# A change to a kernel

A Trainium2 kernel in raw Bass. Each change is traced through the code before it is run; then its result is given, and at the end why.

## The inputs

From the reference program:

~~~python
kernel_name = 'mk_adj_ffn_d1_adj_r2_6eced2'
~~~

The reference program's inputs, by name, type and shape:

~~~text
x: float32 [2048, 512]
adj: float32 [2048, 2048]
L0_ffn_shared_w1: float32 [1024, 512]
L0_ffn_shared_w2: float32 [512, 1024]
L0_ffn_expert_w1: float32 [8, 1024, 512]
L0_ffn_expert_w2: float32 [8, 512, 1024]
L0_ffn_router_w: float32 [8, 512]
L0_ffn_ln_gamma: float32 [512]
L0_ffn_ln_beta: float32 [512]
~~~

## The kernel

This version passes the check below. Parts that the changes do not touch are left out, as marked.

~~~python
from contextlib import ExitStack
import concourse.bass as bass
from concourse import mybir
ALU = mybir.AluOpType
ACT = mybir.ActivationFunctionType
F32 = mybir.dt.float32
F16 = mybir.dt.float16
BF16 = mybir.dt.bfloat16
I32 = mybir.dt.int32
AX_X = mybir.AxisListType.X
ds = bass.ds
P = 128
N = 2048
D = 512
F = 1024
E = 8
UNITS = E + 1
NT = N // P
DB = D // P
FB = F // P
EPS = 1e-5
QMIN = 1e-5
Z_GROUPS = [(0, 8, (0, 1, 2, 3, 4, 5, 6, 7)), (8, 4, (0, 1, 2, 3)), (12, 4, (4, 5, 0, 1))]
Y_GROUPS = [(0, 6), (6, 6), (12, 4)]
G0_COLS = Z_GROUPS[0][1] * P
REST = N - G0_COLS
UNROLL = 4
A_SCALE = 256.0
U_SCALE = 16.0
CHUNK = 1024
CHUNKS = UNITS * F * D // (P * CHUNK)
ROUNDS = 4
ROUND_STEPS = 2 * NT // ROUNDS
EARLY = 6
EARLY0 = CHUNKS - ROUNDS * EARLY
MACROS = 12
STEPS = len(Y_GROUPS) * NT // MACROS
CH = CHUNKS // MACROS
KINDS = CH + 1
ROUTED_TILES = N // P + E - 1
TILES = NT + ROUTED_TILES
BASE_W = D + 1
PAD = N
def build(nc, x, adj, adj_t, w1, w2, router_t, gamma, beta, out):
    with ExitStack() as ctx:
        def sb(name, shape, dt):
            return ctx.enter_context(nc.sbuf_tensor(name, shape, dt))
        def sem(name):
            return ctx.enter_context(nc.semaphore(name))
        x1_dram = nc.dram_tensor("x1_scratch", [N, D], F32, kind="Internal").ap()
        h_dram = nc.dram_tensor("h_scratch", [N + P, 2 * D], F16, kind="Internal").ap()
        base_dram = nc.dram_tensor("base_scratch", [N + P, BASE_W], F32, kind="Internal").ap()
        s2_dram = nc.dram_tensor("s2_scratch", [UNITS, D], F32, kind="Internal").ap()
        list_dram = nc.dram_tensor("list_scratch", [P * ROUTED_TILES, 1], I32, kind="Internal").ap()
# ... lines 55 to 58 left out
        s_hi = region[:, o:o + NT * REST]; o += NT * REST
        s_lo = region[:, o:o + NT * REST]; o += NT * REST
        u_hi = region[:, o:o + NT * D]; o += NT * D
        u_lo = region[:, o:o + NT * D]; o += NT * D
        a_in = region[:, o:o + 4 * 2 * N].bitcast(F32).rearrange("p (b n) -> p b n", b=4); o += 8 * N
        t_in = region[:, o:o + 2 * 2 * N].bitcast(F32).rearrange("p (b n) -> p b n", b=2)
# ... lines 65 to 67 left out
        xhat = zreg[:, :].bitcast(F32).rearrange("p (t d) -> p t d", t=NT)
# ... lines 69 to 76 left out
        HL = Y_GROUPS[0][1] * P
        hl_z = work[:, 0:4 * G0_COLS].rearrange("p (b h n) -> p b h n", b=2, h=2)
        hl = work[:, 0:4 * HL].rearrange("p (b h n) -> p b h n", b=2, h=2)
        at = work[:, 4 * HL:8 * HL].bitcast(F32).rearrange("p (b n) -> p b n", b=2)
# ... lines 81 to 88 left out
        xb = sb("xb", [P, 2, D], F32)
        hb = sb("hb", [P, 2, 2 * D], F16)
# ... lines 91 to 97 left out
        stb = sb("stb", [P, 2, 6], F32)
        mvb = sb("mvb", [P, 2, 2], F32)
        rb = sb("rb", [P, 2, 2], F32)
# ... lines 101 to 113 left out
        def late(shape, dt=F32):
            n = 1
            for v in shape:
                n *= v
            words = n if dt != F16 else n // 2
            v = zf[:, taken[0]:taken[0] + words]
            taken[0] += words
            v = v.bitcast(dt) if dt != F32 else v
            return v.rearrange("p (a b) -> p a b", a=shape[0]) if len(shape) == 2 else v
# ... lines 123 to 147 left out
        bank = [ctx.enter_context(nc.psum_tensor(f"bank{i}", [P, 512], F32)) for i in range(8)]
# ... lines 149 to 154 left out
        x_in = [sem("x_in0"), sem("x_in1")]
        small_in = sem("small_in")
        a_loaded = [sem(f"a_loaded{i}") for i in range(4)]
        t_loaded = [sem(f"t_loaded{i}") for i in range(2)]
        consts = sem("consts")
        const0 = sem("const0")
        tri_ok = sem("tri_ok")
        xh_seq = sem("xh_seq")
        xv_ok = sem("xv_ok")
        xr_ok = sem("xr_ok")
        sum_ok = sem("sum_ok")
        shi_ok = sem("shi_ok")
        slo_ok = sem("slo_ok")
        deg_seq = sem("deg_seq")
        deg_ok = sem("deg_ok")
        deg_root = sem("deg_root")
        u_ok = sem("u_ok")
        p1_step = sem("p1_step")
        z_acc = sem("z_acc")
        zhi_ok = sem("zhi_ok")
        zlo_ok = sem("zlo_ok")
        at_loaded = [sem("at_loaded0"), sem("at_loaded1")]
        athi_ok = sem("athi_ok")
        atlo_ok = sem("atlo_ok")
        p2_step = sem("p2_step")
# ... lines 180 to 189 left out
        ln_seq = sem("ln_seq")
        ln_var = sem("ln_var")
# ... lines 192 to 195 left out
        hhi_ok = sem("hhi_ok")
        hlo_ok = sem("hlo_ok")
# ... lines 198 to 231 left out
        pool_waits = sem("pool_waits")
        dve_waits = sem("dve_waits")
        idx_ok = [sem("idx_ok_h"), sem("idx_ok_base"), sem("idx_ok_out")]
        gate_ok = sem("gate_ok")
# ... lines 236 to 239 left out
        x_t = x.rearrange("(t p) d -> p t d", p=P)
# ... lines 241 to 243 left out
        DEG = 3
        XOPS = 3 * UNROLL + 1
        LN_OPS = 3
        WOPS1, WOPS2 = 5, 4
        WOPS = CH * WOPS1 + WOPS2
        EARLY_OPS = EARLY * WOPS2
        EARLY_CHUNKS = ROUNDS * EARLY
        def slot_count(n, b):
            return (n - b) * 8
        def early(rnd, s):
            return EARLY * rnd + s, 2, EARLY0 + EARLY * rnd + s
        def later(m, s):
            return (EARLY_CHUNKS + KINDS * m + s,) + ((1, CH * m + s) if s < CH else (2, m))
        block = ctx.enter_context(nc.Block())
        @block.sync
        def _(sp):
            sp.dma_start(xhat[:, 0:UNROLL, :], x_t[:, 0:UNROLL, :]).then_inc(x_in[0], 16)
            def load_a(j, s, first):
                if not first:
                    sp.wait_ge(slo_ok, j - 3)
                sp.dma_start(a_in[:, s, :], adj_j[ds(j, 1), :, :].rearrange("a p n -> (a p) n")).then_inc(a_loaded[s], 16)
                if not (first and s < 2):
                    sp.wait_ge(sum_ok, j - 1)
                sp.dma_start(t_in[:, s % 2, :], adjt_j[ds(j, 1), :, :].rearrange("a p n -> (a p) n")
                             ).then_inc(t_loaded[s % 2], 16)
            load_a(0, 0, True)
            sp.dma_start(xhat[:, UNROLL:NT, :], x_t[:, UNROLL:NT, :]).then_inc(x_in[1], 16)
            for s in range(1, UNROLL):
                load_a(s, s, True)
            with sp.Fori(1, NT // UNROLL) as i:
                for s in range(UNROLL):
                    load_a(UNROLL * i + s, s, False)
            sp.dma_start(gb[:, 0, :], gamma.rearrange("(a d) -> a d", a=1).to_broadcast([P, D])).then_inc(small_in, 16)
            sp.dma_start(gb[:, 1, :], beta.rearrange("(a d) -> a d", a=1).to_broadcast([P, D])).then_inc(small_in, 16)
            sp.dma_start(rt[:, :, :], router_t.rearrange("(b p) e -> p b e", p=P)).then_inc(small_in, 16)
            def load_w(chunk, b, first):
                q, kind, c = chunk
                if not first:
                    sp.wait_ge(tern_ok, q - 1)
# ... lines 283 to 290 left out
            with sp.Fori(1, ROUNDS) as rnd:
                for s in range(EARLY):
                    load_w(early(rnd, s), s % 2, False)
            def macro(g, m, first):
                c0, nc_ = Y_GROUPS[g][0] * P, Y_GROUPS[g][1] * P
                for s in range(STEPS):
                    if not (first and s < 2):
                        sp.wait_ge(atlo_ok, STEPS * m + s - 1)
                    j = STEPS * (m - g * NT // STEPS) + s
                    sp.dma_start(at[:, s % 2, 0:nc_],
                                 adjt_j[ds(j, 1), :, c0:c0 + nc_].rearrange("a p n -> (a p) n")
                                 ).then_inc(at_loaded[s % 2], 16)
                    load_w(later(m, s), s % 2, False)
            sp.wait_ge(z_acc, 1)
            for g in range(3):
                m0 = g * NT // STEPS
                macro(g, m0, g == 0)
                if g == 0:
                    sp.wait_ge(z_acc, 3)
                    sp.dma_start(xg_r[:, :, :], x_t[:, 0:12, :]).then_inc(xg_in[0], 16)
                with sp.Fori(m0 + 1, m0 + NT // STEPS) as m:
                    macro(g, m, False)
# ... lines 313 to 319 left out
            def load_shared(n, b):
                sp.dma_start(hrow[:, b, :], h_dram[ds(n * P, P), :]).then_inc(hrow_in[b], 16)
            def load_base(n, b):
                sp.dma_start(s2bc[:, b, :], s2_dram[0:1, :].to_broadcast([P, D])).then_inc(s2_in[b], 16)
                sp.dma_start(base_t[:, b, 0:D], x1_dram[ds(n * P, P), :]).then_inc(base_in[b], 16)
# ... lines 325 to 332 left out
            def shared_loads(i, last=False):
                for b in range(2):
                    if not (last and b):
                        sp.wait_ge(tr2_ok, 2 * i + b)
                        load_shared(2 * i + b + 1, 1 - b)
                    sp.wait_ge(y_stored[b], 16 * i)
                    load_base(2 * i + b, b)
# ... lines 340 to 358 left out
        def _(pool):
            def pool_wait(s, value):
                pool.wait_ge(s, value)
                pool.sem_inc(pool_waits, 1)
            nc.gpsimd.memset(ident[:], 0.0).then_inc(const0, 1)
            nc.gpsimd.memset(ident2[:], 0.0).then_inc(const0, 1)
            nc.gpsimd.memset(ones[:], 1.0).then_inc(const0, 1)
            pool.wait_ge(const0, 3)
            nc.gpsimd.affine_select(out=ident[:], in_=ident[:], compare_op=ALU.not_equal, fill=1.0, base=0,
                                    pattern=[[-1, P]], channel_multiplier=1).then_inc(consts, 1)
            nc.gpsimd.affine_select(out=ident2[:], in_=ident2[:], compare_op=ALU.not_equal, fill=2.0 * A_SCALE,
                                    base=0, pattern=[[-1, P]], channel_multiplier=1).then_inc(consts, 1)
            nc.gpsimd.affine_select(out=tri[:], in_=ones[:], compare_op=ALU.is_gt, fill=0.0, base=0,
                                    pattern=[[1, P]], channel_multiplier=-1).then_inc(consts, 1)
            nc.gpsimd.iota(tok[:, :], pattern=[[P, NT]], base=0, channel_multiplier=1).then_inc(consts, 1)
            nc.gpsimd.iota(padl[:, :], pattern=[[0, ROUTED_TILES]], base=PAD, channel_multiplier=1).then_inc(consts, 1)
            nc.gpsimd.iota(tn[:, :], pattern=[[1, ROUTED_TILES]], base=0, channel_multiplier=0,
                           allow_small_or_imprecise_dtypes=True).then_inc(consts, 1)
            nc.gpsimd.memset(unit[:, 0:NT], 0).then_inc(consts, 1)
            nc.gpsimd.memset(power[:, :], -0.5).then_inc(consts, 1)
            pool.wait_ge(consts, 8)
            def x_root(batch):
                pool.wait_ge(xv_ok, batch + 1)
                nc.gpsimd.tensor_tensor(r4[:, 1, :], r4[:, 0, :], power[:, :], ALU.pow).then_inc(xr_ok, 1)
            def round_roots(i, last):
                for s in range(UNROLL):
                    pool.wait_ge(deg_ok, UNROLL * i + s + 1)
                    nc.gpsimd.tensor_tensor(dv[:, s % 2, 3:4], dv[:, s % 2, 2:3], power[:, 0:1],
                                            ALU.pow).then_inc(deg_root, 1)
                if not last:
                    x_root(i + 1)
            x_root(0)
            with pool.Fori(0, NT // UNROLL - 1) as i:
                round_roots(i, False)
            round_roots(NT // UNROLL - 1, True)
            pool.dma_start(list_dram.rearrange("(p n) a -> p (n a)", p=P), padl[:, :]).then_inc(pads_stored, 16)
            def norm_pair(t):
                for b in range(2):
                    pool.dma_start(xb[:, b, :], x1_dram[ds((t + b) * P, P), :]).then_inc(xb_in[b], 16)
                for r in range(2):
                    for b in range(2):
                        pool.wait_ge(ln_var, 2 * t + 2 * r + b + 1)
                        nc.gpsimd.tensor_tensor(rb[:, b, 1:2], rb[:, b, 0:1], power[:, 0:1], ALU.pow).then_inc(ln_root, 1)
                for b in range(2):
                    pool.wait_ge(ln_normed, t + b + 1)
                    nc.gpsimd.tensor_tensor(xb[:, b, :], xb[:, b, :], gb[:, 0, :], ALU.mult).then_inc(h_seq, 1)
                    pool.wait_ge(h_seq, t + b + 1)
                    nc.gpsimd.tensor_tensor(xb[:, b, :], xb[:, b, :], gb[:, 1, :], ALU.add).then_inc(h_ok, 1)
                for b in range(2):
                    pool_wait(hlo_ok, t + b + 1)
                    pool.dma_start(h_dram[ds((t + b) * P, P), :], hb[:, b, :]).then_inc(h_stored[b], 16)
            pool.wait_ge(small_in, 48)
            for g in range(2):
                pool.wait_ge(x1_stored, 16 * (g + 1))
                with pool.Fori(3 * g, 3 * g + 3) as i:
# ... lines 414 to 417 left out
            for b in range(2):
                pool.wait_ge(h_stored[b], 16 * NT // 2)
            pool.wait_ge(hlo_ok, NT)
            nc.gpsimd.memset(zero_row, 0.0).then_inc(zero_ok, 1)
            pool.wait_ge(zero_ok, 1)
            pool.dma_start(h_dram[N:N + P, :], zero_row[:, 0:D].bitcast(F16)).then_inc(pads_stored, 16)
# ... lines 424 to 426 left out
            for t in range(NT):
                pool.indirect_dma_start(
                    out=list_dram, out_offset=bass.IndirectOffsetOnAxis(ap=ri[:, 3, t:t + 1], axis=0),
                    in_=tok[:, t:t + 1], in_offset=None).then_inc(scat, 16)
            pool.wait_ge(list_in, 16)
            pool.wait_ge(gate_stored, 16)
            for b in range(2):
                pool.wait_ge(y_stored[b], 16 * NT // 2)
            def tokens(n, b, use):
                at_ = idx[:, 2 * use + b:2 * use + b + 1]
                nc.gpsimd.tensor_copy(at_, lst[:, ds(n - NT, 1)]).then_inc(idx_ok[use], 1)
                pool_wait(idx_ok[use], n - NT + 1)
                return bass.IndirectOffsetOnAxis(ap=at_, axis=0)
            def gather_h(n, b):
                pool.indirect_dma_start(out=hrow[:, b, :], out_offset=None, in_=h_dram,
                                        in_offset=tokens(n, b, 0)).then_inc(hrow_got[b], 16)
            def gather_base(n, b):
                pool.indirect_dma_start(out=base_t[:, b, :], out_offset=None, in_=base_dram,
                                        in_offset=tokens(n, b, 1)).then_inc(base_got[b], 16)
            def scatter(n, b):
                pool_wait(y_ok, n + 1)
                pool.indirect_dma_start(out=out, out_offset=tokens(n, b, 2), in_=o_t[:, b, :], in_offset=None,
                                        bounds_check=N - 1, oob_is_err=False).then_inc(out_stored[b], 16)
            def turn(n, b):
                pool_wait(tr2_ok, n + 2)
                gather_h(n + 3, 1 - b)
                scatter(n, b)
                gather_base(n + 2, b)
            for b in range(2):
                gather_h(NT + b, b)
                gather_base(NT + b, b)
            pool_wait(tr2_ok, NT + 1)
            gather_h(NT + 2, 0)
            with pool.Fori(0, (ROUTED_TILES - 3) // 2) as i:
# ... lines 461 to 469 left out
        def _(act):
            def split_s(j, b, first):
                act.wait_ge(sum_ok, j + 1)
                if not (first and j < 2):
                    act.wait_ge(p1_step, j - 1)
                    act.wait_ge(deg_ok, j - 1)
                nc.scalar.activation(hl_z[:, b % 2, 0, :], a_in[:, b, 0:G0_COLS], ACT.Copy, scale=A_SCALE,
                                     accum_out=rs[:, b % 2, 0:1]).then_inc(shi_ok, 1)
                nc.scalar.activation(s_hi[:, ds(j * REST, REST)], a_in[:, b, G0_COLS:N], ACT.Copy, scale=A_SCALE,
                                     accum_out=rs[:, b % 2, 1:2]).then_inc(shi_ok, 1)
            for s in range(UNROLL):
                split_s(s, s, True)
            with act.Fori(1, NT // UNROLL) as i:
                for s in range(UNROLL):
                    split_s(UNROLL * i + s, s, False)
            def z_high(g):
                t0, count, banks = Z_GROUPS[g]
                act.wait_ge(z_acc, g + 1)
                for k in range(count):
                    nc.scalar.activation(z_hi[:, t0 + k, :], acc[banks[k]], ACT.Copy,
                                         scale=dinvz[:, t0 + k:t0 + k + 1]).then_inc(zhi_ok, 1)
            def sums(chunk, b, first):
                q, kind, c = chunk
                act.wait_ge(raw_loaded[b], 8 * (q - b) + 16)
                if not first:
                    act.wait_ge(tr_ok, q - 1)
                for a in range(2):
                    ins = nc.scalar.activation(tern[:, b, a * D:(a + 1) * D], raw[:, b, a * D:(a + 1) * D], ACT.Abs,
                                               accum_out=asum[:, b, a:a + 1])
                    ins.then_inc(abs_ok, 1)
            def store_w(chunk, b):
                q, kind, c = chunk
                act.wait_ge(tr_ok, q + 1)
                dst = w1t if kind == 1 else w2t
                nc.scalar.activation(dst[:, ds(c * CHUNK, CHUNK)], pst[b], ACT.Copy).then_inc(wt_ok, 1)
            act.wait_ge(dinvz_ok, 1)
            z_high(0)
            def early_round(rnd, first):
                for s in range(EARLY):
                    sums(early(rnd, s), s % 2, first and s < 2)
                    if not (first and s < 2):
                        store_w(early(rnd, s - 2) if s >= 2 else early(rnd - 1, s - 2 + EARLY), s % 2)
            early_round(0, True)
            early_round(1, False)
            z_high(1)
            early_round(2, False)
            early_round(3, False)
            z_high(2)
            def macro(g, m, first, norm_t=None):
                nc_ = Y_GROUPS[g][1] * P
                for s in range(STEPS):
                    b = s % 2
                    J = STEPS * m + s
                    act.wait_ge(at_loaded[b], 16 * (2 * m + s // 2 + 1))
                    if not (first and s < 2):
                        act.wait_ge(p2_step, J - 1)
                    nc.scalar.activation(hl[:, b, 0, 0:nc_], at[:, b, 0:nc_], ACT.Copy,
                                         scale=A_SCALE).then_inc(athi_ok, 1)
                    sums(later(m, s), b, False)
                    if isinstance(m, int) and m == 8 and s == 2:
                        act.wait_ge(x1_stored, 32)
                    if s >= 2:
                        store_w(later(m, s - 2), b)
                    elif first:
                        store_w(early(ROUNDS - 1, s - 2 + EARLY), b)
                    else:
                        store_w(later(m - 1, s - 2 + KINDS), b)
                    if s == STEPS - 1 and norm_t is not None:
                        for e in range(2):
                            h_high(norm_t + e, e)
            def h_high(t, b):
                act.wait_ge(h_ok, t + 1)
                if not (isinstance(t, int) and t < 2):
                    act.wait_ge(h_stored[b], slot_count(t, b))
                nc.scalar.activation(hb[:, b, 0:D], xb[:, b, :], ACT.Copy).then_inc(hhi_ok, 1)
            def store_x1(g, xg):
                t0, count = Y_GROUPS[g]
                act.wait_ge(x1_ok, t0 + count)
                act.dma_start(x1_t[:, t0:t0 + count, :], xg).then_inc(x1_stored, 16)
            macro(0, 0, True)
            with act.Fori(1, 4) as m:
                macro(0, m, False)
            store_x1(0, xg_r[:, 0:6, :])
            macro(1, 4, False)
            with act.Fori(5, 8) as m:
                macro(1, m, False, 2 * m - 10)
            store_x1(1, xg_r[:, 6:12, :])
            macro(2, 8, False)
            with act.Fori(9, 12) as m:
                macro(2, m, False, 2 * m - 12)
            for s in range(2):
                store_w(later(MACROS - 1, KINDS - 2 + s), s)
            store_x1(2, xg_z)
            def columns(n, b, lead):
                act.wait_ge(tr2_ok, n + 1)
                if lead >= 2:
                    act.wait_ge(m1_ok, n - 1)
                nc.scalar.activation(ht[:, b, :], ps_ht, ACT.Copy).then_inc(ht_ok, 1)
            def tile(n, b, lead):
                for half in range(2):
                    act.wait_ge(pre_ok, 2 * n + half + 1)
                    if lead >= 1:
                        act.wait_ge(h1lo_ok, 2 * n + half - 1)
                    cols = slice(half * 512, half * 512 + 512)
                    nc.scalar.activation(h1[:, cols], pre[:, cols], ACT.Silu).then_inc(h1_ok, 1)
                    if lead >= 2:
                        act.wait_ge(m2_ok, n - 1)
                    act.wait_ge(h1_ok, 2 * n + half + 1)
                    nc.scalar.activation(h1hl[:, b, 0, cols], h1[:, cols], ACT.Copy, scale=U_SCALE).then_inc(h1hi_ok, 1)
            def shared_store(n, b):
                act.wait_ge(y_ok, n + 1)
                act.dma_start(base_dram[ds(n * P, P), 0:D], base_t[:, b, 0:D]).then_inc(y_stored[b], 16)
# ... lines 582 to 619 left out
        def _(dve):
            def chained(ins, s, value):
                ins.then_inc(s, 1)
                dve.wait_ge(s, value)
            dve.wait_ge(consts, 8)
            def x_stats(batch, s):
                t = UNROLL * batch + s
                chained(nc.vector.bn_stats(st4[:, s, :], xhat[:, ds(t, 1), :].rearrange("p a d -> p (a d)")),
                        xh_seq, XOPS * batch + 2 * s + 1)
                dve.sem_inc(dve_waits, 1)
                nc.vector.bn_aggr(mv4[:, s, :], st4[:, s, :]).then_inc(xh_seq, 1)
            def x_normed(batch):
                dve.wait_ge(xh_seq, XOPS * batch + 2 * UNROLL)
                nc.vector.tensor_scalar(r4[:, 0, :], mv4[:, :, 1], EPS, None, ALU.add).then_inc(xv_ok, 1)
                dve.wait_ge(xr_ok, batch + 1)
                chained(nc.vector.tensor_scalar(r4[:, 2, :], r4[:, 1, :], U_SCALE, None, ALU.mult),
                        xh_seq, XOPS * batch + 2 * UNROLL + 1)
                for s in range(UNROLL):
                    xs = xhat[:, ds(UNROLL * batch + s, 1), :].rearrange("p a d -> p (a d)")
                    nc.vector.tensor_scalar(xs, xs, mv4[:, s, 0:1], r4[:, 2, s:s + 1],
                                            ALU.subtract, ALU.mult).then_inc(xh_seq, 1)
            def sum_s(i, s):
                j = UNROLL * i + s
                dve.wait_ge(a_loaded[s], 16 * i + 16)
                dve.wait_ge(t_loaded[s % 2], 32 * i + 16 * (s // 2) + 16)
                nc.vector.tensor_tensor(a_in[:, s, :], a_in[:, s, :], t_in[:, s % 2, :], ALU.add).then_inc(sum_ok, 1)
            def finish(i, s):
                j = UNROLL * i + s
                b = s % 2
                raw_deg, deg, safe, root = [dv[:, b, k:k + 1] for k in range(4)]
                n = [0]
                def step(ins):
                    n[0] += 1
                    chained(ins, deg_seq, DEG * j + n[0])
                dve.wait_ge(shi_ok, 2 * j + 2)
                step(nc.vector.tensor_tensor(raw_deg, rs[:, b, 0:1], rs[:, b, 1:2], ALU.add))
                step(nc.vector.tensor_scalar(deg, raw_deg, 0.5 / A_SCALE, 1.0, ALU.mult, ALU.add))
                nc.vector.tensor_scalar(safe, deg, 1e-30, None, ALU.max).then_inc(deg_ok, 1)
                nc.vector.scalar_tensor_tensor(out=hl_z[:, b, 1, :], in0=a_in[:, s, 0:G0_COLS], scalar=A_SCALE,
                                               in1=hl_z[:, b, 0, :], op0=ALU.mult, op1=ALU.subtract)
                nc.vector.scalar_tensor_tensor(out=s_lo[:, ds(j * REST, REST)], in0=a_in[:, s, G0_COLS:N],
                                               scalar=A_SCALE, in1=s_hi[:, ds(j * REST, REST)], op0=ALU.mult,
                                               op1=ALU.subtract).then_inc(slo_ok, 1)
                dve.wait_ge(deg_root, j + 1)
                step(nc.vector.scalar_tensor_tensor(out=dinv[:, ds(j, 1)], in0=deg, scalar=0.0, in1=root,
                                                    op0=ALU.is_gt, op1=ALU.mult))
                dve.wait_ge(xh_seq, XOPS * i + XOPS)
                xj = xhat[:, ds(j, 1), :].rearrange("p a d -> p (a d)")
                chained(nc.vector.tensor_scalar(u_hi[:, ds(j * D, D)], xj, dinv[:, ds(j, 1)], None, ALU.mult), u_ok, 2 * j + 1)
                nc.vector.scalar_tensor_tensor(out=u_lo[:, ds(j * D, D)], in0=xj, scalar=dinv[:, ds(j, 1)],
                                               in1=u_hi[:, ds(j * D, D)], op0=ALU.mult,
                                               op1=ALU.subtract).then_inc(u_ok, 1)
            def stream_round(i, last):
                for s in range(UNROLL):
                    if s < UNROLL - 1:
                        sum_s(i, s + 1)
                    elif not last:
                        sum_s(i + 1, 0)
                    if not last:
                        x_stats(i + 1, s)
                    finish(i, s)
                if not last:
                    x_normed(i + 1)
            dve.wait_ge(x_in[0], 16)
            for s in range(UNROLL):
                x_stats(0, s)
            x_normed(0)
            sum_s(0, 0)
            dve.wait_ge(x_in[1], 16)
            with dve.Fori(0, NT // UNROLL - 1) as i:
                stream_round(i, False)
            stream_round(NT // UNROLL - 1, True)
            nc.vector.tensor_scalar(dinvz[:, :], dinv[:, :], 0.5 / A_SCALE, None, ALU.mult).then_inc(dinvz_ok, 1)
            def z_low(g):
                t0, count, banks = Z_GROUPS[g]
                dve.wait_ge(z_acc, g + 1)
                for k in range(count):
                    dve.wait_ge(zhi_ok, t0 + k + 1)
                    nc.vector.scalar_tensor_tensor(out=z_lo[:, t0 + k, :], in0=acc[banks[k]],
                                                   scalar=dinvz[:, t0 + k:t0 + k + 1], in1=z_hi[:, t0 + k, :],
                                                   op0=ALU.mult, op1=ALU.subtract).then_inc(zlo_ok, 1)
            def ternary(chunk, b, base, done):
                q, kind, c = chunk
                n = [done]
                def step(ins):
                    n[0] += 1
                    chained(ins, w_seq, base + n[0])
                dve.wait_ge(abs_ok, 2 * q + 2)
                if kind == 1:
                    k, width, scale = 2, D, s1[:, ds(2 * c, 2)]
                    step(nc.vector.tensor_scalar(scale, asum[:, b, 0:2], 1.0 / width, QMIN, ALU.mult, ALU.max))
                else:
                    k, width, scale = 1, F, s2[:, ds(c, 1)]
                    step(nc.vector.tensor_scalar(thr[:, b, 0, 1:2], asum[:, b, 0:1], asum[:, b, 1:2], None, ALU.add))
                    step(nc.vector.tensor_scalar(scale, thr[:, b, 0, 1:2], 1.0 / width, QMIN, ALU.mult, ALU.max))
                nc.vector.tensor_scalar(thr[:, b, 0, 0:k], scale, 0.5, None, ALU.mult)
                step(nc.vector.tensor_scalar(thr[:, b, 1, 0:k], scale, -0.5, None, ALU.mult))
                for a in range(k):
                    cols = slice(a * width, (a + 1) * width)
                    step(nc.vector.tensor_scalar(tern[:, b, cols], raw[:, b, cols], thr[:, b, 1, a:a + 1], None, ALU.is_lt))
                for a in range(k):
                    cols = slice(a * width, (a + 1) * width)
                    ins = nc.vector.scalar_tensor_tensor(out=tern[:, b, cols], in0=raw[:, b, cols],
                                                         scalar=thr[:, b, 0, a:a + 1], in1=tern[:, b, cols],
                                                         op0=ALU.is_gt, op1=ALU.subtract)
                    if a == k - 1:
                        ins.then_inc(tern_ok, 1)
                    else:
                        step(ins)
                return n[0]
            def early_round(rnd):
                done = 0
                for s in range(EARLY):
                    done = ternary(early(rnd, s), s % 2, EARLY_OPS * rnd, done)
# ... lines 734 to 740 left out
            def norm_part(part, t, b):
                x1b, base = xb[:, b, :], 5 * (t - b)
                mean, var = mvb[:, b, 0:1], mvb[:, b, 1:2]
                if part == 0:
                    dve.wait_ge(xb_in[b], slot_count(t, b) + 16)
                    base = base + 2 * b
                if part in (1, 2):
                    dve.wait_ge(ln_root, 2 * (t - b) + 2 * (part - 1) + b + 1)
                    ins = nc.vector.tensor_scalar(x1b, x1b, mean, rb[:, b, 1:2], ALU.subtract, ALU.mult)
                    if part == 2:
                        ins.then_inc(ln_normed, 1)
                    else:
                        base = base + 4 + 3 * b + 1
                        chained(ins, ln_seq, base)
                if part in (0, 1):
                    chained(nc.vector.bn_stats(stb[:, b, :], x1b), ln_seq, base + 1)
                    dve.sem_inc(dve_waits, 1)
                    chained(nc.vector.bn_aggr(mvb[:, b, :], stb[:, b, :]), ln_seq, base + 2)
                    nc.vector.tensor_scalar(rb[:, b, 0:1], var, EPS, None, ALU.add).then_inc(ln_var, 1)
                if part == 3:
                    dve.wait_ge(hhi_ok, t + 1)
                    nc.vector.tensor_tensor(hb[:, b, D:2 * D], x1b, hb[:, b, 0:D], ALU.subtract).then_inc(hlo_ok, 1)
            def norm_parts(part, t):
                for b in range(2):
                    norm_part(part, t + b, b)
            def macro(g, m, norm_t=None):
                nc_ = Y_GROUPS[g][1] * P
                done = 0
                for s in range(STEPS):
                    b = s % 2
                    dve.wait_ge(athi_ok, STEPS * m + s + 1)
                    nc.vector.scalar_tensor_tensor(out=hl[:, b, 1, 0:nc_], in0=at[:, b, 0:nc_], scalar=A_SCALE,
                                                   in1=hl[:, b, 0, 0:nc_], op0=ALU.mult,
                                                   op1=ALU.subtract).then_inc(atlo_ok, 1)
                    done = ternary(later(m, s), b, ROUNDS * EARLY_OPS + WOPS * m, done)
                    if norm_t is not None:
                        norm_parts(s, norm_t)
            def x1_of_group(g, xg):
                t0, count = Y_GROUPS[g]
                dve.wait_ge(xg_in[g // 2], 16)
                dve.wait_ge(p2_step, NT * (g + 1))
                for k in range(count):
                    nc.vector.scalar_tensor_tensor(out=xg[:, k, :], in0=acc[k], scalar=1.0 / (A_SCALE * U_SCALE),
                                                   in1=xg[:, k, :], op0=ALU.mult, op1=ALU.add).then_inc(x1_ok, 1)
            macro(0, 0)
            with dve.Fori(1, 4) as m:
                macro(0, m)
            x1_of_group(0, xg_r[:, 0:6, :])
            macro(1, 4)
            with dve.Fori(5, 8) as m:
                macro(1, m, 2 * m - 10)
            x1_of_group(1, xg_r[:, 6:12, :])
            macro(2, 8)
            with dve.Fori(9, 12) as m:
                macro(2, m, 2 * m - 12)
            x1_of_group(2, xg_z)
            r_n = [0]
            def rstep(ins):
                r_n[0] += 1
                chained(ins, r_seq, r_n[0])
# ... lines 801 to 806 left out
            LO = 4
            def tile(n, b, shared, lead, u):
                for half in range(2):
                    dve.wait_ge(m1_ok, n + 1)
                    if lead >= 1:
                        dve.wait_ge(h1_ok, 2 * n + half - 1)
                    nc.vector.tensor_tensor(
                        pre[:, half * 512:(half + 1) * 512].rearrange("p (f t) -> p f t", f=4),
                        ps_h[b][half][:, :].rearrange("p (f t) -> p f t", f=4),
                        s1[:, ds(u * FB + half * 4, 4)].rearrange("p (f a) -> p f a", a=1).to_broadcast([P, 4, P]),
                        ALU.mult).then_inc(pre_ok, 1)
                if shared:
                    route(n, b)
                for half in range(2):
                    dve.wait_ge(h1hi_ok, 2 * n + half + 1)
                    cols = slice(half * 512, half * 512 + 512)
                    nc.vector.scalar_tensor_tensor(out=h1hl[:, b, 1, cols], in0=h1[:, cols], scalar=U_SCALE,
                                                   in1=h1hl[:, b, 0, cols], op0=ALU.mult,
                                                   op1=ALU.subtract).then_inc(h1lo_ok, 1)
            def route(n, b):
                k = [0]
                def step(ins):
                    k[0] += 1
                    chained(ins, l_seq, LO * n + k[0])
# ... lines 831 to 835 left out
                step(nc.vector.tensor_reduce(mx[:, ds(n, 1)], row(lg), AX_X, ALU.max))
                nc.vector.tensor_scalar(row(hot), row(lg), mx[:, ds(n, 1)], None, ALU.is_equal).then_inc(l_ok, 1)
            def output(n, b, shared, lead):
                dve.wait_ge(m2_ok, n + 1)
                dve.wait_ge(s2_in[b], slot_count(n, b) + 16)
                if shared:
                    dve.wait_ge(base_in[b], slot_count(n, b) + 16)
                else:
                    dve.wait_ge(base_got[b], slot_count(n - NT, b) + 16)
                    if lead >= 2:
                        dve.wait_ge(out_stored[b], slot_count(n - NT, b))
                chained(nc.vector.scalar_tensor_tensor(out=s2bc[:, b, :], in0=ps_y[b][:, :], scalar=1.0 / U_SCALE,
                                                       in1=s2bc[:, b, :], op0=ALU.mult, op1=ALU.mult), y_seq, n + 1)
                if shared:
                    nc.vector.tensor_tensor(base_t[:, b, 0:D], base_t[:, b, 0:D], s2bc[:, b, :],
                                            ALU.add).then_inc(y_ok, 1)
                else:
                    nc.vector.scalar_tensor_tensor(out=o_t[:, b, :], in0=s2bc[:, b, :], scalar=base_t[:, b, D:D + 1],
                                                   in1=base_t[:, b, 0:D], op0=ALU.mult, op1=ALU.add).then_inc(y_ok, 1)
            tile(0, 0, True, 0, 0)
            norm_parts(0, 12)
            tile(1, 1, True, 1, 0)
            norm_parts(1, 12)
            output(0, 0, True, 0)
            norm_parts(2, 12)
            tile(2, 0, True, 2, 0)
            norm_parts(3, 12)
            output(1, 1, True, 1)
            tile(3, 1, True, 2, 0)
            norm_parts(0, 14)
            output(2, 0, True, 2)
            norm_parts(1, 14)
            tile(4, 0, True, 2, 0)
            norm_parts(2, 14)
            output(3, 1, True, 2)
            tile(5, 1, True, 2, 0)
            norm_parts(3, 14)
            output(4, 0, True, 2)
            with dve.Fori(3, NT // 2) as i:
                tile(2 * i, 0, True, 2, 0)
                output(2 * i - 1, 1, True, 2)
                tile(2 * i + 1, 1, True, 2, 0)
                output(2 * i, 0, True, 2)
            q = [0]
            def rs_(ins):
                q[0] += 1
                chained(ins, rt_seq, q[0])
# ... lines 883 to 888 left out
            nc.vector.tensor_tensor(lg[:, :, :], lg[:, :, :],
                                    mx.rearrange("p (t a) -> p t a", a=1).to_broadcast([P, NT, E]),
                                    ALU.subtract).then_inc(l_ok, 1)
            output(NT - 1, 1, True, 2)
            dve.wait_ge(cnt_ok, 1)
# ... lines 894 to 930 left out
            def load_unit(n):
                return dve.value_load(unit[0:1, ds(n, 1)], min_val=0, max_val=UNITS - 1)
# ... lines 933 to 948 left out
        def _(pe):
            def parts(dst, a_hi, a_lo, b_hi, b_lo, start):
                nc.tensor.matmul(dst, a_hi, b_hi, start=start, stop=False, skip_group_check=True)
                nc.tensor.matmul(dst, a_hi, b_lo, start=False, stop=False, skip_group_check=True)
                return nc.tensor.matmul(dst, a_lo, b_hi, start=False, stop=False, skip_group_check=True)
            def block_j(j, s, start):
                pe.wait_ge(u_ok, 2 * j + 2)
                for k in range(Z_GROUPS[0][1]):
                    c = slice(k * P, (k + 1) * P)
                    last = parts(acc[k], hl_z[:, s % 2, 0, c], hl_z[:, s % 2, 1, c], u_hi[:, ds(j * D, D)],
                                 u_lo[:, ds(j * D, D)], start)
                last.then_inc(p1_step, 1)
            pe.wait_ge(consts, 8)
            for s in range(UNROLL):
                block_j(s, s, s == 0)
# ... lines 964 to 966 left out
            def add_identity(g, u, start):
                t0, count, banks = Z_GROUPS[g]
                for k in range(count):
                    t = t0 + k
                    last = nc.tensor.matmul(acc[banks[k]], ident2[:, :], u[:, t * D:(t + 1) * D], start=start,
                                            stop=False, skip_group_check=True)
                return last
            def turn_w(chunk, b, first):
                q, kind, c = chunk
                pe.wait_ge(tern_ok, q + 1)
                if not first:
                    pe.wait_ge(wt_ok, q - 1)
                for k in range(8):
                    dst = (k % 4) * 2 + k // 4 if kind == 1 else k
                    last = nc.tensor.transpose(pst[b][:, dst * P:(dst + 1) * P], tern[:, b, k * P:(k + 1) * P], ident[:, :])
                last.then_inc(tr_ok, 1)
            add_identity(0, u_hi, False)
            add_identity(0, u_lo, False).then_inc(z_acc, 1)
            def early_round(g, rnd, first):
                t0, count, banks = Z_GROUPS[g]
                for k8 in range(ROUND_STEPS):
                    j = ROUND_STEPS * (rnd - 2 * (g - 1)) + k8
                    for k in range(count):
                        a0 = j * REST + ((t0 + k) * P - G0_COLS)
                        parts(acc[banks[k]], s_hi[:, ds(a0, P)], s_lo[:, ds(a0, P)], u_hi[:, ds(j * D, D)],
                              u_lo[:, ds(j * D, D)], False)
                    if k8 < EARLY and not (first and k8 == 0):
                        turn_w(early(rnd, k8 - 1) if k8 else early(rnd - 1, EARLY - 1), (k8 - 1) % 2, first and k8 <= 2)
            pe.wait_ge(zlo_ok, 8)
            add_identity(1, u_hi, True)
            early_round(1, 0, True)
            early_round(1, 1, False)
            add_identity(1, u_lo, False).then_inc(z_acc, 1)
            pe.wait_ge(zlo_ok, 10)
            add_identity(2, u_hi, True)
            with pe.Fori(2, 4) as rnd:
                early_round(2, rnd, False)
            add_identity(2, u_lo, False).then_inc(z_acc, 1)
            def macro(g, m, first):
                t0, count = Y_GROUPS[g]
                for s in range(STEPS):
                    b = s % 2
                    pe.wait_ge(atlo_ok, STEPS * m + s + 1)
                    j = STEPS * (m - g * NT // STEPS) + s
                    zj_hi = z_hi[:, ds(j, 1), :].rearrange("p a d -> p (a d)")
                    zj_lo = z_lo[:, ds(j, 1), :].rearrange("p a d -> p (a d)")
                    for k in range(count):
                        if first and s == 0 and g:
                            pe.wait_ge(x1_ok, Y_GROUPS[g - 1][0] + k + 1)
                        c = slice(k * P, (k + 1) * P)
                        last = parts(acc[k], hl[:, b, 0, c], hl[:, b, 1, c], zj_hi, zj_lo, first and s == 0)
                    last.then_inc(p2_step, 1)
                    if s:
                        turn_w(later(m, s - 1), (s - 1) % 2, False)
                    elif isinstance(m, int) and m == 0:
                        turn_w(early(ROUNDS - 1, EARLY - 1), 1, False)
                    else:
                        turn_w(later(m - 1, KINDS - 1), 1, False)
            pe.wait_ge(zlo_ok, NT)
            for g in range(3):
                m0 = g * NT // STEPS
# ... lines 1028 to 1078 left out
            def shared_turn(n, b, lead, second=True):
                first_product(n, b, lead, 0)
                rows_to_columns(n + 1, 1 - b, True)
                logits(n, b)
                if second:
                    second_product(n - 1, 1 - b, 0 if lead < 2 or lead == 3 else 2, 0)
# ... lines 1085 to 1103 left out
            def load_unit(n):
                return pe.value_load(unit[0:1, ds(n, 1)], min_val=0, max_val=UNITS - 1)
            def routed_turn(n, b):
                first_product(n, b, 2, load_unit(n))
                rows_to_columns(n + 1, 1 - b, False)
                second_product(n - 1, 1 - b, 2, load_unit(n - 1))
# ... lines 1110 to 1119 left out
def kernel(x, adj, L0_ffn_shared_w1, L0_ffn_shared_w2, L0_ffn_expert_w1, L0_ffn_expert_w2, L0_ffn_router_w,
# ... lines 1121 to 1135 left out
    args = [nc.dram_tensor(f"in_{k}", v.shape, mybir.dt.from_np(v.dtype), kind="ExternalInput").ap()
            for k, v in arrays.items()]
    out = nc.dram_tensor("out", (N, D), F32, kind="ExternalOutput").ap()
# ... lines 1139 to 1142 left out
~~~

## The check

Each version is built for the chip and then run in the instruction-level simulator with its race detector on. The run must end, and the outputs must be finite and agree with the reference within bounds. A version can fail by a data race, a semaphore race, a deadlock, NaN or inf, wrong values, a read of memory that it has not written, or a refusal by the build. The simulator fills memory that was never written with NaN and refuses most reads of bytes that still belong to an earlier tile.

## Change 1, to the kernel above

~~~diff
--- before.py
+++ after.py
@@ -163,6 +163,7 @@
         xv_ok = sem("xv_ok")
         xr_ok = sem("xr_ok")
         sum_ok = sem("sum_ok")
+        rest_ok = sem("rest_ok")
         shi_ok = sem("shi_ok")
         slo_ok = sem("slo_ok")
         deg_seq = sem("deg_seq")
@@ -264,15 +265,24 @@
                 sp.dma_start(a_in[:, s, :], adj_j[ds(j, 1), :, :].rearrange("a p n -> (a p) n")).then_inc(a_loaded[s], 16)
                 if not (first and s < 2):
                     sp.wait_ge(sum_ok, j - 1)
+                    sp.wait_ge(rest_ok, j - 1)
                 sp.dma_start(t_in[:, s % 2, :], adjt_j[ds(j, 1), :, :].rearrange("a p n -> (a p) n")
                              ).then_inc(t_loaded[s % 2], 16)
             load_a(0, 0, True)
-            sp.dma_start(xhat[:, UNROLL:NT, :], x_t[:, UNROLL:NT, :]).then_inc(x_in[1], 16)
-            for s in range(1, UNROLL):
+            def load_x(batch):
+                sp.dma_start(xhat[:, ds(UNROLL * batch, UNROLL), :], x_t[:, ds(UNROLL * batch, UNROLL), :]
+                             ).then_inc(x_in[1], 16)
+            load_a(1, 1, True)
+            load_x(1)
+            for s in range(2, UNROLL):
                 load_a(s, s, True)
-            with sp.Fori(1, NT // UNROLL) as i:
+            with sp.Fori(1, NT // UNROLL - 1) as i:
                 for s in range(UNROLL):
                     load_a(UNROLL * i + s, s, False)
+                    if s == 1:
+                        load_x(i + 1)
+            for s in range(UNROLL):
+                load_a(NT - UNROLL + s, s, False)
             sp.dma_start(gb[:, 0, :], gamma.rearrange("(a d) -> a d", a=1).to_broadcast([P, D])).then_inc(small_in, 16)
             sp.dma_start(gb[:, 1, :], beta.rearrange("(a d) -> a d", a=1).to_broadcast([P, D])).then_inc(small_in, 16)
             sp.dma_start(rt[:, :, :], router_t.rearrange("(b p) e -> p b e", p=P)).then_inc(small_in, 16)
@@ -380,14 +390,24 @@
             def x_root(batch):
                 pool.wait_ge(xv_ok, batch + 1)
                 nc.gpsimd.tensor_tensor(r4[:, 1, :], r4[:, 0, :], power[:, :], ALU.pow).then_inc(xr_ok, 1)
+            def sum_rest(i, s):
+                pool.wait_ge(a_loaded[s], 16 * i + 16)
+                pool.wait_ge(t_loaded[s % 2], 32 * i + 16 * (s // 2) + 16)
+                nc.gpsimd.tensor_tensor(a_in[:, s, G0_COLS:N], a_in[:, s, G0_COLS:N], t_in[:, s % 2, G0_COLS:N],
+                                        ALU.add).then_inc(rest_ok, 1)
             def round_roots(i, last):
                 for s in range(UNROLL):
+                    if s < UNROLL - 1:
+                        sum_rest(i, s + 1)
+                    elif not last:
+                        sum_rest(i + 1, 0)
                     pool.wait_ge(deg_ok, UNROLL * i + s + 1)
                     nc.gpsimd.tensor_tensor(dv[:, s % 2, 3:4], dv[:, s % 2, 2:3], power[:, 0:1],
                                             ALU.pow).then_inc(deg_root, 1)
                 if not last:
                     x_root(i + 1)
             x_root(0)
+            sum_rest(0, 0)
             with pool.Fori(0, NT // UNROLL - 1) as i:
                 round_roots(i, False)
             round_roots(NT // UNROLL - 1, True)
@@ -404,6 +424,10 @@
                     nc.gpsimd.tensor_tensor(xb[:, b, :], xb[:, b, :], gb[:, 0, :], ALU.mult).then_inc(h_seq, 1)
                     pool.wait_ge(h_seq, t + b + 1)
                     nc.gpsimd.tensor_tensor(xb[:, b, :], xb[:, b, :], gb[:, 1, :], ALU.add).then_inc(h_ok, 1)
+                for b in range(2):
+                    pool.wait_ge(hhi_ok, t + b + 1)
+                    nc.gpsimd.tensor_tensor(hb[:, b, D:2 * D], xb[:, b, :], hb[:, b, 0:D],
+                                            ALU.subtract).then_inc(hlo_ok, 1)
                 for b in range(2):
                     pool_wait(hlo_ok, t + b + 1)
                     pool.dma_start(h_dram[ds((t + b) * P, P), :], hb[:, b, :]).then_inc(h_stored[b], 16)
@@ -475,6 +499,7 @@
                     act.wait_ge(deg_ok, j - 1)
                 nc.scalar.activation(hl_z[:, b % 2, 0, :], a_in[:, b, 0:G0_COLS], ACT.Copy, scale=A_SCALE,
                                      accum_out=rs[:, b % 2, 0:1]).then_inc(shi_ok, 1)
+                act.wait_ge(rest_ok, j + 1)
                 nc.scalar.activation(s_hi[:, ds(j * REST, REST)], a_in[:, b, G0_COLS:N], ACT.Copy, scale=A_SCALE,
                                      accum_out=rs[:, b % 2, 1:2]).then_inc(shi_ok, 1)
             for s in range(UNROLL):
@@ -515,16 +540,18 @@
             early_round(2, False)
             early_round(3, False)
             z_high(2)
-            def macro(g, m, first, norm_t=None):
+            def high(g, J, b, first=False):
                 nc_ = Y_GROUPS[g][1] * P
+                act.wait_ge(at_loaded[b], 8 * (J - b) + 16)
+                if not first:
+                    act.wait_ge(p2_step, J - 1)
+                nc.scalar.activation(hl[:, b, 0, 0:nc_], at[:, b, 0:nc_], ACT.Copy, scale=A_SCALE).then_inc(athi_ok, 1)
+            def macro(g, m, first, norm_t=None, high_done=False):
                 for s in range(STEPS):
                     b = s % 2
                     J = STEPS * m + s
-                    act.wait_ge(at_loaded[b], 16 * (2 * m + s // 2 + 1))
-                    if not (first and s < 2):
-                        act.wait_ge(p2_step, J - 1)
-                    nc.scalar.activation(hl[:, b, 0, 0:nc_], at[:, b, 0:nc_], ACT.Copy,
-                                         scale=A_SCALE).then_inc(athi_ok, 1)
+                    if s or not high_done:
+                        high(g, J, b, first and s < 2)
                     sums(later(m, s), b, False)
                     if isinstance(m, int) and m == 8 and s == 2:
                         act.wait_ge(x1_stored, 32)
@@ -549,12 +576,14 @@
             macro(0, 0, True)
             with act.Fori(1, 4) as m:
                 macro(0, m, False)
+            high(1, 16, 0)
             store_x1(0, xg_r[:, 0:6, :])
-            macro(1, 4, False)
+            macro(1, 4, False, high_done=True)
             with act.Fori(5, 8) as m:
                 macro(1, m, False, 2 * m - 10)
+            high(2, 32, 0)
             store_x1(1, xg_r[:, 6:12, :])
-            macro(2, 8, False)
+            macro(2, 8, False, high_done=True)
             with act.Fori(9, 12) as m:
                 macro(2, m, False, 2 * m - 12)
             for s in range(2):
@@ -642,7 +671,8 @@
                 j = UNROLL * i + s
                 dve.wait_ge(a_loaded[s], 16 * i + 16)
                 dve.wait_ge(t_loaded[s % 2], 32 * i + 16 * (s // 2) + 16)
-                nc.vector.tensor_tensor(a_in[:, s, :], a_in[:, s, :], t_in[:, s % 2, :], ALU.add).then_inc(sum_ok, 1)
+                nc.vector.tensor_tensor(a_in[:, s, 0:G0_COLS], a_in[:, s, 0:G0_COLS], t_in[:, s % 2, 0:G0_COLS],
+                                        ALU.add).then_inc(sum_ok, 1)
             def finish(i, s):
                 j = UNROLL * i + s
                 b = s % 2
@@ -676,6 +706,8 @@
                     elif not last:
                         sum_s(i + 1, 0)
                     if not last:
+                        if s == 0:
+                            dve.wait_ge(x_in[1], 16 * i + 16)
                         x_stats(i + 1, s)
                     finish(i, s)
                 if not last:
@@ -685,7 +717,6 @@
                 x_stats(0, s)
             x_normed(0)
             sum_s(0, 0)
-            dve.wait_ge(x_in[1], 16)
             with dve.Fori(0, NT // UNROLL - 1) as i:
                 stream_round(i, False)
             stream_round(NT // UNROLL - 1, True)
@@ -744,36 +775,34 @@
                 if part == 0:
                     dve.wait_ge(xb_in[b], slot_count(t, b) + 16)
                     base = base + 2 * b
-                if part in (1, 2):
+                else:
                     dve.wait_ge(ln_root, 2 * (t - b) + 2 * (part - 1) + b + 1)
                     ins = nc.vector.tensor_scalar(x1b, x1b, mean, rb[:, b, 1:2], ALU.subtract, ALU.mult)
                     if part == 2:
                         ins.then_inc(ln_normed, 1)
-                    else:
-                        base = base + 4 + 3 * b + 1
-                        chained(ins, ln_seq, base)
-                if part in (0, 1):
-                    chained(nc.vector.bn_stats(stb[:, b, :], x1b), ln_seq, base + 1)
-                    dve.sem_inc(dve_waits, 1)
-                    chained(nc.vector.bn_aggr(mvb[:, b, :], stb[:, b, :]), ln_seq, base + 2)
-                    nc.vector.tensor_scalar(rb[:, b, 0:1], var, EPS, None, ALU.add).then_inc(ln_var, 1)
-                if part == 3:
-                    dve.wait_ge(hhi_ok, t + 1)
-                    nc.vector.tensor_tensor(hb[:, b, D:2 * D], x1b, hb[:, b, 0:D], ALU.subtract).then_inc(hlo_ok, 1)
+                        return
+                    base = base + 4 + 3 * b + 1
+                    chained(ins, ln_seq, base)
+                chained(nc.vector.bn_stats(stb[:, b, :], x1b), ln_seq, base + 1)
+                dve.sem_inc(dve_waits, 1)
+                chained(nc.vector.bn_aggr(mvb[:, b, :], stb[:, b, :]), ln_seq, base + 2)
+                nc.vector.tensor_scalar(rb[:, b, 0:1], var, EPS, None, ALU.add).then_inc(ln_var, 1)
             def norm_parts(part, t):
                 for b in range(2):
                     norm_part(part, t + b, b)
-            def macro(g, m, norm_t=None):
+            def low(g, J, b):
                 nc_ = Y_GROUPS[g][1] * P
+                dve.wait_ge(athi_ok, J + 1)
+                nc.vector.scalar_tensor_tensor(out=hl[:, b, 1, 0:nc_], in0=at[:, b, 0:nc_], scalar=A_SCALE,
+                                               in1=hl[:, b, 0, 0:nc_], op0=ALU.mult, op1=ALU.subtract).then_inc(atlo_ok, 1)
+            def macro(g, m, norm_t=None, low_done=False):
                 done = 0
                 for s in range(STEPS):
                     b = s % 2
-                    dve.wait_ge(athi_ok, STEPS * m + s + 1)
-                    nc.vector.scalar_tensor_tensor(out=hl[:, b, 1, 0:nc_], in0=at[:, b, 0:nc_], scalar=A_SCALE,
-                                                   in1=hl[:, b, 0, 0:nc_], op0=ALU.mult,
-                                                   op1=ALU.subtract).then_inc(atlo_ok, 1)
+                    if s or not low_done:
+                        low(g, STEPS * m + s, b)
                     done = ternary(later(m, s), b, ROUNDS * EARLY_OPS + WOPS * m, done)
-                    if norm_t is not None:
+                    if norm_t is not None and s < 3:
                         norm_parts(s, norm_t)
             def x1_of_group(g, xg):
                 t0, count = Y_GROUPS[g]
@@ -785,12 +814,14 @@
             macro(0, 0)
             with dve.Fori(1, 4) as m:
                 macro(0, m)
+            low(1, 16, 0)
             x1_of_group(0, xg_r[:, 0:6, :])
-            macro(1, 4)
+            macro(1, 4, low_done=True)
             with dve.Fori(5, 8) as m:
                 macro(1, m, 2 * m - 10)
+            low(2, 32, 0)
             x1_of_group(1, xg_r[:, 6:12, :])
-            macro(2, 8)
+            macro(2, 8, low_done=True)
             with dve.Fori(9, 12) as m:
                 macro(2, m, 2 * m - 12)
             x1_of_group(2, xg_z)
@@ -859,7 +890,6 @@
             output(0, 0, True, 0)
             norm_parts(2, 12)
             tile(2, 0, True, 2, 0)
-            norm_parts(3, 12)
             output(1, 1, True, 1)
             tile(3, 1, True, 2, 0)
             norm_parts(0, 14)
@@ -869,7 +899,6 @@
             norm_parts(2, 14)
             output(3, 1, True, 2)
             tile(5, 1, True, 2, 0)
-            norm_parts(3, 14)
             output(4, 0, True, 2)
             with dve.Fori(3, NT // 2) as i:
                 tile(2 * i, 0, True, 2, 0)
~~~

### Trace

1. Hunks in diff order.
 - A new semaphore `rest_ok`.
 - sp: `load_a` gains `rest_ok >= j-1` before the `t_in` load. The single 12-tile `xhat` load becomes three 4-tile loads on `x_in[1]`, and the loop covers i=1,2 with a last round unrolled.
 - pool: `sum_rest` adds `a_in[:, s, G0_COLS:N]`.
 - pool `norm_pair`: the low half of `hb` is now computed here and increments `hlo_ok`.
 - act: `rest_ok >= j+1` before the `s_hi` write. `high` is split from `macro`, and J=16 and J=32 are hoisted above `store_x1`.
 - dve: `sum_s` is narrowed to the first G0_COLS columns, and the `x_in[1]` wait moves into `stream_round`. `norm_part` loses part 3. `low` is split out and hoisted for J=16 and J=32, and the tail calls `norm_parts(3, ...)` are gone.

2. Constants: NT=16, UNROLL=4, G0_COLS=1024, REST=1024. CHUNKS=9·1024·512/131072=36, MACROS=12, CH=3, KINDS=4, STEPS=3·16/12=4.

3. Does every `xhat` tile still get loaded? Batch 0 comes from `x_in[0]`, batch 1 from `load_x(1)`, and batches 2 and 3 from `load_x(i + 1)` at i=1,2. `load_a` covers 0; 1; 2,3; 4..11 in the loop; then `NT - UNROLL + s` = 12..15. Each tile is loaded once and its slot is j mod 4.

4. Three DMAs share `x_in[1]`. The Trainium skill warns that two DMAs in flight on one semaphore can meet a wait early. Can `load_x(2)` start before `load_x(1)` has landed and been waited for?
 `load_x(2)` follows `load_a(5, 1, False)`, which waits `slo_ok >= 2`. The first `slo_ok` increment is in `finish(0,0)`, and DVE passes `dve.wait_ge(x_in[1], 16 * i + 16)` with i=0 (value 16) before that. `load_x(3)` follows `load_a(9)`, which waits `slo_ok >= 6`; tile 4's `slo_ok` follows the wait for 32 in round 1. Only one load is in flight at each wait, so a value of 16, 32 or 48 has one meaning.

5. Do these loads create a cycle? Round 0, s=0: `sum_s(0,1)` needs `load_a(1)`, then x batch 1, which is issued next with no wait. Round 1 needs x batch 2, issued after `load_a(5)`: `slo_ok>=2`, `sum_ok>=4`, `rest_ok>=4`, all from round 0. Round 2 needs `load_a(9)`: `slo_ok>=6`, `sum_ok>=8`, `rest_ok>=8`, all from round 1. Round 3 has `last` true and performs no x wait. No cycle appears. `x_stats(i+1, s)` for s=1..3 reads the same batch already waited for at s=0.

6. `a_in` and `t_in` with two adders. Pool writes columns 1024..2047, DVE columns 0..1023: disjoint.
 - `t_in` slot reuse: tile j waits `sum_ok>=j-1` and `rest_ok>=j-1`, so both readers of tile j-2 are finished.
 - `a_in` slot reuse: tile j waits `slo_ok >= j-3`, tile j-4's final DVE read. That read waited `shi_ok >= 2*j+2` for its tile; the second increment came after act's `rest_ok` wait. Pool's write therefore precedes the reload through act and DVE.
 - First trip: `load_a(2)` writes a fresh `a_in` slot, and its `t_in` slot 0 waits on both sums ≥1.
 Since both consumers have finished before a successor DMA on `a_loaded[s]` or `t_loaded[s%2]`, those thresholds also stay unambiguous: pool uses the same values as DVE (`16*i+16`; `32*i+16*(s//2)+16`).

7. Who reads the rest columns? Act's `s_hi` Copy waits `act.wait_ge(rest_ok, j + 1)`. DVE's `s_lo` reads the same columns under `shi_ok >= 2j+2`, which carries the pool add transitively. The hl_z Copy reads only 0:1024, under `sum_ok >= j+1`.

8. Pool order against deadlock: x_root(0), sum_rest(0,0), then per step j: sum_rest(j+1), root(j). sum_rest(j+1) needs load j+1: `slo_ok>=j-2`, `sum_ok>=j`, `rest_ok>=j`. Tile j-3's `slo_ok` is emitted before DVE needs `deg_root` of j-3, so nothing there needs root(j). finish(j) needs act's second Copy, hence sum_rest(j), which pool issued before root(j-1).
 At s=3, sum_rest(4i+4) needs `slo_ok>=4i+1`, already reached; then x_root(i+1) waits `xv_ok`, which DVE emits after finish(i,3), after root 4i+3. In the last round, s=3 skips the sum. Total `rest_ok` = 1 + 4·3 + 3 = 16, matching act's last wait of 16.

9. Legality of pool operands: the add is fp32 in SBUF; the hb subtract takes fp32 xb, fp16 hb and fp16 out, also SBUF. Pool cannot access PSUM, and none is touched. The Trainium skill describes the ordinary GPSIMD elementwise path as computing in fp32, so the residual before rounding to fp16 keeps its precision.

10. `hb` low half on pool. `xb` was last written by pool's own `add` (`h_ok`); the skill warns that consecutive Pool instructions are not a barrier. The read is after `pool.wait_ge(hhi_ok, t + b + 1)`, and act raises that only after `h_ok >= t+1`. The write to `hb[:, b, D:2*D]` must follow the previous store from this slot: act's `h_high` waits `h_stored[b] >= slot_count(t, b)` for t≥2 (t=2: 16), before `hhi_ok`. The DMA waits `hlo_ok >= t+b+1`, with increments in order b=0, b=1. The next pair's DMA overwrites `xb` only after those waits, so the low read has finished. Sixteen tiles give `hlo_ok` = 16 = NT.

11. Does removing DVE's `hhi_ok` wait break reuse or counts? The next pair's part 0 waits `xb_in[b] >= slot_count+16`, and that load follows pool's `hlo_ok` waits.
 `ln_seq` counts: part 0 gives 1,2 (b=0) and 3,4 (b=1); part 1 starts at 4+3b+1: 5,6,7 then 8,9,10. Ten per pair equals 5·2, as the base steps. Part 2 returns after `ln_normed`, as before. In the tail, `norm_parts(0, 14)` now waits only on the load, itself behind act's `h_high(12)` and `h_high(13)`. The act tail lines are left out. The old DVE stream blocked on those same increments earlier, so DVE now imposes fewer waits.

12. `high`: does the threshold match? For J=4m+s: s=0 and s=1 give 32m+16; s=2 and s=3 give 32m+32. The old form `16*(2m + s//2 + 1)` gives the same. J=16: 144; J=32: 272.
 Act's high(1,16,0) waits `p2_step >= 15`, so step 14, the last user of hl slot 0, is complete. The corresponding sp load needs `atlo_ok >= 15`, from low(14). DVE's low(1,16,0) waits `athi_ok >= 17`.

13. Does the hoist make a cycle with x1? DVE low(16) needs act high(16), which needs no x1. DVE then waits `p2_step >= 16` and drains acc. PE's step 15 needs `atlo_ok >= 16`, given earlier; PE step 16 has `atlo_ok >= 17` and waits `x1_ok` per bank before overwriting it, so early hl data cannot start a bank early. Act's store waits `x1_ok >= 6`, then macro(1,4) skips only s=0's high. J=32 repeats with `p2_step>=31`, `athi_ok>=33`, bank waits 7 to 10. `athi_ok` and `atlo_ok` each still count 48, no step doubled.

14. Weighing: the riskiest new accesses are pool's write of half of `a_in` beside its reload, and the shared `x_in[1]`. The first is closed by `act.wait_ge(rest_ok, j + 1)` feeding `shi_ok` and `slo_ok`; the second by `slo_ok >= j-3` before each later x load. With no printed line left failing, the forecast is that the version passes; the left-out act tail is the remaining uncertainty.

Verdict before the run: it passes the check (chance of passing: 88 in 100).

### Result

The version passed the check.

## Why change 1 passed

A near version was refused by the build:

~~~text
ValueError: I-788: Engine Pool is invalid for TensorScalarPtr instruction. Must be DVE. A scalar_tensor_tensor runs only on the Vector engine (DVE), and the compiler refuses the program. Use nc.vector.scalar_tensor_tensor
  line 1153, in kernel: build(nc, *args, out)
  line 368, in build: @block.gpsimd
  line 407, in _: round_roots(i, False)
  line 397, in round_roots: nc.gpsimd.scalar_tensor_tensor(out=s_lo[:, ds(j * REST, REST)], in0=a_in[:, s, G0_COLS:N],
~~~

From that version to this one (the hunks that bear on the fault; 10 others are left out):

~~~diff
--- before.py
+++ after.py
@@ -263,8 +263,8 @@
                 if not first:
                     sp.wait_ge(slo_ok, j - 3)
-                    sp.wait_ge(rest_ok, j - 3)
                 sp.dma_start(a_in[:, s, :], adj_j[ds(j, 1), :, :].rearrange("a p n -> (a p) n")).then_inc(a_loaded[s], 16)
                 if not (first and s < 2):
                     sp.wait_ge(sum_ok, j - 1)
+                    sp.wait_ge(rest_ok, j - 1)
                 sp.dma_start(t_in[:, s % 2, :], adjt_j[ds(j, 1), :, :].rearrange("a p n -> (a p) n")
                              ).then_inc(t_loaded[s % 2], 16)
@@ -391,11 +391,15 @@
                 pool.wait_ge(xv_ok, batch + 1)
                 nc.gpsimd.tensor_tensor(r4[:, 1, :], r4[:, 0, :], power[:, :], ALU.pow).then_inc(xr_ok, 1)
+            def sum_rest(i, s):
+                pool.wait_ge(a_loaded[s], 16 * i + 16)
+                pool.wait_ge(t_loaded[s % 2], 32 * i + 16 * (s // 2) + 16)
+                nc.gpsimd.tensor_tensor(a_in[:, s, G0_COLS:N], a_in[:, s, G0_COLS:N], t_in[:, s % 2, G0_COLS:N],
+                                        ALU.add).then_inc(rest_ok, 1)
             def round_roots(i, last):
                 for s in range(UNROLL):
-                    j = UNROLL * i + s
-                    pool_wait(shi_ok, 2 * j + 2)
-                    nc.gpsimd.scalar_tensor_tensor(out=s_lo[:, ds(j * REST, REST)], in0=a_in[:, s, G0_COLS:N],
-                                                   scalar=A_SCALE, in1=s_hi[:, ds(j * REST, REST)], op0=ALU.mult,
-                                                   op1=ALU.subtract).then_inc(rest_ok, 1)
+                    if s < UNROLL - 1:
+                        sum_rest(i, s + 1)
+                    elif not last:
+                        sum_rest(i + 1, 0)
                     pool.wait_ge(deg_ok, UNROLL * i + s + 1)
                     nc.gpsimd.tensor_tensor(dv[:, s % 2, 3:4], dv[:, s % 2, 2:3], power[:, 0:1],
@@ -491,4 +500,5 @@
                 nc.scalar.activation(hl_z[:, b % 2, 0, :], a_in[:, b, 0:G0_COLS], ACT.Copy, scale=A_SCALE,
                                      accum_out=rs[:, b % 2, 0:1]).then_inc(shi_ok, 1)
+                act.wait_ge(rest_ok, j + 1)
                 nc.scalar.activation(s_hi[:, ds(j * REST, REST)], a_in[:, b, G0_COLS:N], ACT.Copy, scale=A_SCALE,
                                      accum_out=rs[:, b % 2, 1:2]).then_inc(shi_ok, 1)
@@ -658,5 +672,6 @@
                 dve.wait_ge(a_loaded[s], 16 * i + 16)
                 dve.wait_ge(t_loaded[s % 2], 32 * i + 16 * (s // 2) + 16)
-                nc.vector.tensor_tensor(a_in[:, s, :], a_in[:, s, :], t_in[:, s % 2, :], ALU.add).then_inc(sum_ok, 1)
+                nc.vector.tensor_tensor(a_in[:, s, 0:G0_COLS], a_in[:, s, 0:G0_COLS], t_in[:, s % 2, 0:G0_COLS],
+                                        ALU.add).then_inc(sum_ok, 1)
             def finish(i, s):
                 j = UNROLL * i + s
@@ -672,5 +687,8 @@
                 nc.vector.tensor_scalar(safe, deg, 1e-30, None, ALU.max).then_inc(deg_ok, 1)
                 nc.vector.scalar_tensor_tensor(out=hl_z[:, b, 1, :], in0=a_in[:, s, 0:G0_COLS], scalar=A_SCALE,
-                                               in1=hl_z[:, b, 0, :], op0=ALU.mult, op1=ALU.subtract).then_inc(slo_ok, 1)
+                                               in1=hl_z[:, b, 0, :], op0=ALU.mult, op1=ALU.subtract)
+                nc.vector.scalar_tensor_tensor(out=s_lo[:, ds(j * REST, REST)], in0=a_in[:, s, G0_COLS:N],
+                                               scalar=A_SCALE, in1=s_hi[:, ds(j * REST, REST)], op0=ALU.mult,
+                                               op1=ALU.subtract).then_inc(slo_ok, 1)
                 dve.wait_ge(deg_root, j + 1)
                 step(nc.vector.scalar_tensor_tensor(out=dinv[:, ds(j, 1)], in0=deg, scalar=0.0, in1=root,
~~~

Two places could most easily have broken: splitting the S sum between Pool and DVE, and the engine chosen for each half of the new work.

**Ordering.** Pool writes `a_in[:, s, G0_COLS:N]`. `act.wait_ge(rest_ok, j + 1)` holds the `s_hi` Copy until that add is complete. DVE's `s_lo` reads the same columns behind `dve.wait_ge(shi_ok, 2 * j + 2)`, so it inherits the order. The `a_in` reload waits `slo_ok >= j - 3`, and the `t_in` reload waits on both `sum_ok` and `rest_ok` at `j - 1`.

**Engine.** The near version put the residual itself on Pool: `nc.gpsimd.scalar_tensor_tensor(out=s_lo[...], ...)` in `round_roots`. The message names the rule: `scalar_tensor_tensor` "runs only on the Vector engine (DVE)". The message is the source.

This version keeps that instruction as `nc.vector.scalar_tensor_tensor` in `finish`, raising `slo_ok`. It gives Pool only `nc.gpsimd.tensor_tensor` with `ALU.add` in `sum_rest`, and `ALU.subtract` for `hb` in `norm_pair`. The starting kernel already ran Pool `tensor_tensor` with `ALU.mult` and `ALU.add`, and the build accepted the new ones.

The near version's refusal came at build, so its ordering was not run.

The trace in hindsight. The forecast was right. Steps 6 and 7 decided the ordering. Recounted and agreeing: 16 `rest_ok` increments, thresholds 144 and 272, `ln_seq` ten per pair, bank waits 7 to 10.

Step 9 checked dtypes and memory for Pool, but not which instruction forms Pool accepts; the near version's message shows that this was the live build risk, and the pass settles it for the `tensor_tensor` calls here.

Step 13's bank wait before step 16 rests partly on PE's left-out `macro` calls, which pass `first`. Step 11 leaned on the left-out act tail. The simulator pass settles both there; neither was run on a chip.

To carry over. When elementwise work moves from DVE to Pool, check that the exact instruction form is allowed on Pool, since `scalar_tensor_tensor` is refused there while `tensor_tensor` with `ALU.add` or `ALU.subtract` is accepted here. Then check that every reader of the new engine's part of the split buffer, and every reloader of the buffer, waits, directly or through a chain, on the new engine's semaphore.
